# A change to a kernel

A Trainium2 kernel in raw Bass. Each change is traced through the code before it is run; then its result is given, and at the end why.

## The inputs

From the reference program:

~~~python
kernel_name = 'mk_adaln_attn_ffn_d1_seqx_r8_e2ea29'
~~~

The reference program's inputs, by name, type and shape:

~~~text
x: float32 [8, 128, 128]
fside_BxSxS_0: float32 [8, 128, 128]
itok_B_18_1004: int32 [8]
condB_tauraws: float32 [8]
cond_256: float32 [8, 32]
condB_bn2: float32 [8]
cond_1024: float32 [8, 128]
L0_cond_Wq: float32 [128, 128]
L0_cond_bq: float32 [128]
L0_cond_Wk: float32 [128, 128]
L0_cond_bk: float32 [128]
L0_cond_Wv: float32 [128, 128]
L0_cond_bv: float32 [128]
L0_cond_Wo: float32 [128, 128]
L0_cond_bo: float32 [128]
L0_cond_b_prev: float32 [1, 1, 128]
L0_cond_b_self: float32 [1, 1, 128]
L0_attn_wq: float32 [128, 128]
L0_attn_wkv: float32 [256, 128]
L0_attn_wo: float32 [128, 128]
L0_attn_gamma: float32 [128]
L0_attn_beta: float32 [128]
L0_cond2_tau_ctx: float32 []
L0_cond2_Wg: float32 [128, 256]
L0_cond2_bg: float32 [128]
L0_cond2_Wn1: float32 [32, 128]
L0_cond2_bn1: float32 [32]
L0_cond2_Wsoma: float32 [128, 128]
L0_cond2_bsoma: float32 [128]
L0_cond2_Wtemp: float32 [128, 128]
L0_cond2_btemp: float32 [128]
L0_cond2_Wout: float32 [128, 128]
L0_cond2_gamma: float32 [128]
L0_cond2_beta: float32 [128]
L0_ffn_W1: float32 [8, 128, 512]
L0_ffn_b1: float32 [8, 512]
L0_ffn_W2: float32 [8, 512, 128]
L0_ffn_b2: float32 [8, 128]
L0_ffn_Wr: float32 [128, 8]
L0_ffn_br: float32 [8]
~~~

## The kernel

This version passes the check below. Parts that the changes do not touch are left out, as marked.

~~~python
from contextlib import ExitStack
import concourse.bass as bass
from concourse import mybir
ALU = mybir.AluOpType
ACT = mybir.ActivationFunctionType
AX = mybir.AxisListType
F32 = mybir.dt.float32
BF16 = mybir.dt.bfloat16
I32 = mybir.dt.int32
U32 = mybir.dt.uint32
def fused_layer(nc, A, out):
    NB, T, D = A["x"].shape
    H = 16
    DH = D // H
    G = H // 4
    HALF = NB // 2
    HT = HALF * T
    NT = NB * T
    WINDOW = 16
    NE, _, FF = A["L0_ffn_W1"].shape
    FC = FF // 128
    ND = A["cond_1024"].shape[0]
    NH1 = A["cond_256"].shape[1]
# ... lines 24 to 34 left out
    with ctx:
        sb = lambda name, shape, dt=F32: ctx.enter_context(nc.sbuf_tensor("t_" + name, shape, dt))
        sem = lambda name: ctx.enter_context(nc.semaphore(name))
# ... lines 38 to 51 left out
        cols = sb("cols", [128, 12])
        BQ, BK, BPREV, BSELF, BO, BSOMA, BTEMP, BN1 = range(8)
        ecols = sb("ecols", [128, 2])
        x_tok = sb("x_tok", [128, NB, D])
        ROW = 2 * D + 2
        GATE, TOKEN = 2 * D, 2 * D + 1
        rows = sb("rows", [128, NB, ROW])
        z, x1 = rows[:, :, 0:D], rows[:, :, D:2 * D]
# ... lines 60 to 88 left out
        wB = sb("wB", [128, 3, D])
# ... lines 90 to 92 left out
        mv = sb("mv", [128, NB, 2])
        rstd = sb("rstd", [128, NB])
# ... lines 95 to 100 left out
        wC = sb("wC", [128, 6, D])
        wn1T = sb("wn1T", [128, NH1])
        wn2T = sb("wn2T", [NH1, ND])
        bg_bc = sb("bg_bc", [128, D])
        bn2_bc = sb("bn2_bc", [128, ND])
        blend = sb("blend", [128, ND, D])
        bl_small = sb("bl_small", [128, D])
        tau = sb("tau", [128, ND + 1])
        tau2 = sb("tau2", [128, ND + 1])
        diff = sb("diff", [128, 128])
        ema = sb("ema", [128, ND + 1, 128])
        gamma2 = sb("gamma2", [128, D])
        beta2 = sb("beta2", [128, D])
        x1T = xT
        ctxT = s2T
        mod = sb("mod", [128, NB, ND])
# ... lines 117 to 122 stand in the diff
        br_bc = sb("br_bc", [128, NE])
        b_parts = sb("b_parts", [NE, 3, D], BF16)
        lg = sb("lg", [128, NB, NE])
# ... lines 126 to 148 left out
        q_room = flat(Qs_all, "p a h t -> p (a h t)").bitcast(F32)
        k_room = flat(Ks_all, "p a h t -> p (a h t)").bitcast(F32)
        v_room = flat(v_pad, "p b h e -> p (b h e)")
        t_room = flat(tokA, "p b a c -> p (b a c)")
# ... lines 153 to 162 stand in the diff
        wgate = cut3(v_room, 0, NB, D)
        hsT = cut3(v_room, NB * D, 2, FF)
        ys = cut3(v_room, NB * D + 2 * FF, TILES, D)
# ... lines 166 to 172 left out
        ps = [ctx.enter_context(nc.psum_tensor(f"ps{i}", [128, 512], F32)) for i in range(8)]
# ... lines 174 to 176 left out
        UNITS = G * NB
        PD = 1
# ... lines 179 to 182 left out
        Y0, QK, VW = 2, 3, 6
        HANDOFF = [half * HALF * G + HALF * G - 1 + LAG_OUT for half in range(2)]
# ... lines 185 to 190 stand in the diff
                 ("trX_1", 5), ("qT_1", 0), ("kT_1", 1)]
        order += [("tok_0", 6), ("tok_1", 7), ("tok_2", 4), ("tok_3", 5), ("vp_0", 2)]
        alternating = []
        for t in range(TURNS):
            if t in TOK_AT:
                alternating += [f"tok_{TOK_AT[t]}"]
# ... lines 197 to 203 stand in the diff
                u = t - lag
                if 0 <= u < UNITS and u % G == G - 1:
                    alternating += [f"{name}_{u // G}"]
            alternating += [f"y0T_{half}" for half in handoff(t, Y0)]
# ... lines 208 to 216 stand in the diff
        for name, bank in order:
            job[name] = (bank, served[bank])
            served[bank] += 1
        misc_full = [sem(f"bank_full{i}") for i in range(8)]
        misc_read = [sem(f"bank_read{i}") for i in range(8)]
        bank_of = lambda name: ps[job[name][0]]
        def job_wait_free(eng, name):
            bank, n = job[name]
            if n:
                eng.wait_ge(misc_read[bank], n)
        def job_full(ins, name):
            ins.then_inc(misc_full[job[name][0]], 1)
        def job_wait_full(eng, name):
            eng.wait_ge(misc_full[job[name][0]], job[name][1] + 1)
        def job_read(ins, name):
            ins.then_inc(misc_read[job[name][0]], 1)
        def job_wait_read(eng, name):
            eng.wait_ge(misc_read[job[name][0]], job[name][1] + 1)
# ... lines 235 to 261 left out
        ld_wb, ld_wcr, ld_c, ld_f, ld_brow = sem("ld_wb"), sem("ld_wcr"), sem("ld_c"), sem("ld_f"), sem("ld_brow")
        ld_tau, ld_braw, ld_g1, ld_blend = sem("ld_tau"), sem("ld_braw"), sem("ld_g1"), sem("ld_blend")
        sb_full, sb_read = sem("sb_full"), sem("sb_read")
        wo_padded = sem("wo_padded")
        stats_ready = sem("stats_ready")
        mv_ready, rstd_ready = sem("mv_ready"), sem("rstd_ready")
        x1_ready, xb_ready = sem("x1_ready"), sem("xb_ready")
# ... lines 269 to 274 stand in the diff
        mod_sig, mod_ready = sem("mod_sig"), sem("mod_ready")
        Gd_ready, Gp_ready, G_used, ema_full, ema_read = sem("Gd_ready"), sem("Gp_ready"), sem("G_used"), sem("ema_full"), sem("ema_read")
        sg_ready, z_ready = sem("sg_ready"), sem("z_ready")
# ... lines 278 to 288 left out
        half_of = lambda b: b // HALF
        bc_mid = lambda ap, n: ap.unsqueeze(1).broadcast_to([ap.shape[0], n, ap.shape[1]])
        bc_last = lambda ap, n: ap.unsqueeze(2).broadcast_to([ap.shape[0], ap.shape[1], n])
        block = ctx.enter_context(nc.Block())
        @block.sync
        def _(sp):
            col = lambda a: a.rearrange("(p o) -> p o", o=1)
# ... lines 296 to 339 left out
            sp.dma_start(beta1[:], A["L0_attn_beta"].partition_broadcast(128)).then_inc(ld_g1, 16)
            sp.dma_start(wc_raw[:, 0:2, :], A["L0_cond2_Wg"].rearrange("e (a c) -> e a c", a=2)).then_inc(ld_wcr, 16)
            for i, n in enumerate(("Wsoma", "Wtemp", "Wout")):
                sp.dma_start(wc_raw[:, 2 + i, :], A[f"L0_cond2_{n}"]).then_inc(ld_wcr, 16)
            sp.dma_start(wn1_raw[:], A["L0_cond2_Wn1"]).then_inc(ld_wcr, 16)
            sp.dma_start(wn2_raw[:], A["cond_256"]).then_inc(ld_wcr, 16)
            sp.dma_start(b1_raw[:], A["L0_ffn_b1"].rearrange("e (c p) -> (e c) p", p=128)).then_inc(ld_wcr, 16)
            for dst, n in ((bg_bc, "L0_cond2_bg"), (bn2_bc, "condB_bn2"), (gamma2, "L0_cond2_gamma"),
                           (beta2, "L0_cond2_beta"), (br_bc, "L0_ffn_br")):
                sp.dma_start(dst[:], A[n].partition_broadcast(128)).then_inc(ld_c, 16)
            sp.dma_start(cols[:, BSOMA:BSOMA + 1], col(A["L0_cond2_bsoma"])).then_inc(ld_c, 16)
# ... lines 351 to 356 stand in the diff
            sp.dma_start(b_dram.rearrange("q e f -> e q f"), b_parts[:]).then_inc(b_out, 16)
            for half in range(2):
                sp.wait_ge(s2_full, G * HALF * (half + 1))
                sp.dma_start(Qs[RMASK:R0, half], bc_mid(ones_row[:, HT:2 * HT], H)).then_inc(stack_in[half], 16)
# ... lines 361 to 365 left out
            sp.dma_start(W1[:], A["L0_ffn_W1"].rearrange("e d f -> d e f")).then_inc(ld_f, 16)
            sp.dma_start(W2[:], A["L0_ffn_W2"].rearrange("e (k p) d -> p e k d", p=128)).then_inc(ld_f, 16)
# ... lines 368 to 373 left out
        def _(pool):
            steps = [0]
            def link(ins):
                steps[0] += 1
                ins.then_inc(pool_step, 1)
                pool.wait_ge(pool_step, steps[0])
# ... lines 380 to 391 left out
            def zero_values(half):
                bs = slice(half * HALF, half * HALF + HALF)
# ... lines 394 to 421 left out
            pool.tensor_tensor(blend[:], blend[:], bc_mid(bl_small[:], ND), ALU.mult).then_inc(blend_ready, 1)
# ... lines 423 to 428 left out
            pool.tensor_tensor(b_parts[:, 2, :], b_rest[:], b_parts[:, 1, :], ALU.subtract).then_inc(b_split, 1)
            pool.wait_ge(ema_exp, 1)
            pool.affine_select(ema[:], ema[:], pattern=[[0, ND + 1], [1, 128]], compare_op=ALU.is_ge,
                               fill=0.0, base=0, channel_multiplier=-1).then_inc(ema_ready, 1)
# ... lines 433 to 438 stand in the diff
                                    base=0, channel_multiplier=-1))
            link(pool.iota(em8[:], pattern=[[1, NE]], base=-NE, channel_multiplier=0,
# ... lines 441 to 455 left out
            def inverse_std(n, bs):
                pool.wait_ge(mv_ready, HALF * (n + 1))
                link(pool.tensor_scalar(rstd[:, bs], mv[:, bs, 1], EPS, None, ALU.add))
                pool.tensor_tensor(rstd[:, bs], rstd[:, bs], mhalf[:, bs], ALU.pow).then_inc(rstd_ready, 1)
            inverse_std(0, slice(0, HALF))
            inverse_std(1, slice(HALF, NB))
            for b in range(NB):
                k = b % 2
                pool.wait_ge(gated_ready, half_of(b) + 1)
                pool.wait_ge(mod_ready, half_of(b) + 1)
                if b >= 2:
                    pool.wait_ge(G_used, b - 1)
                ds = slice(ND - PD, ND)
# ... lines 469 to 476 stand in the diff
            pool.wait_ge(token_no, 1)
            pool.wait_ge(z_zeroed, 16)
            for b in range(NB):
                pool.indirect_dma_start(out=z_dram, out_offset=bass.IndirectOffsetOnAxis(slot[:, b:b + 1], 0),
                                        in_=rows[:, b, :], in_offset=None).then_inc(z_out, 16)
            for i in range(TILES):
                pool.wait_ge(y_read, i + 1)
                pool.indirect_dma_start(
                    out=out.rearrange("b s c -> (b s) c"),
                    out_offset=bass.IndirectOffsetOnAxis(zs[:, i, TOKEN:TOKEN + 1].bitcast(U32), 0),
                    in_=ys[:, i, :], in_offset=None, bounds_check=NT - 1, oob_is_err=False).then_inc(y_out, 16)
            pool.wait_ge(y_out, 16 * TILES)
        @block.tensor
        def _(pe):
            def transposes(name, src, count, wait=None):
                job_wait_free(pe, name)
                for i in range(count):
                    m = pe.transpose(bank_of(name)[:, i * 128:(i + 1) * 128], src(i), ident[:])
                job_full(m, name)
# ... lines 496 to 507 left out
            def project_q(half):
                cs = slice(half * HT, half * HT + HT)
                job_wait_read(pe, f"trS2_{half}")
                dense(f"qT_{half}", w_dh[:, 0, :], s2T[:, cs], HT)
            def project_k(half):
                cs = slice(half * HT, half * HT + HT)
                job_wait_read(pe, f"trX_{half}")
                dense(f"kT_{half}", w_dh[:, 1, :], xT[:, cs], HT)
            def project_tok(b):
                dense(f"tok_{b}", s2T[:, b * T:(b + 1) * T], wqkv[:].rearrange("p a b -> p (a b)"), 3 * D)
            def four_batches(name, half, src, rhs):
                job_wait_free(pe, name)
                for i in range(HALF):
# ... lines 521 to 526 stand in the diff
                u = b * G + g
                if u == 0:
                    job_wait_read(pe, "qT_1")
                    job_wait_read(pe, "kT_1")
                if b % HALF == 0 and g == 0:
                    pe.wait_ge(rows_in[half_of(b)], 32)
                    pe.wait_ge(stack_in[half_of(b)], 16 * 2 * NSLOT)
# ... lines 534 to 569 left out
            def wide(name, lhsT, rhs):
                dense(name, lhsT, rhs, HT)
# ... lines 572 to 581 left out
            def weight_job(i):
                if i == 1:
                    pe.wait_ge(ld_wb, 16 * 6)
                    transposes("wB", lambda k: w_raw[:, k, :], 3)
                if i == 2:
                    pe.wait_ge(wo_padded, 1)
                    transposes("wO", lambda k: wo_rp[:, 4 * k:4 * k + 4, :].rearrange("p a b -> p (a b)"), 4)
# ... lines 589 to 594 stand in the diff
                    pe.transpose(bank[:, 0:128], wc_raw[:, 4, :], ident[:])
                    pe.transpose(bank[:, 128:128 + NH1], wn1_raw[:], ident[0:NH1, 0:NH1])
                    pe.transpose(bank[0:NH1, 160:160 + ND], wn2_raw[:], ident[0:ND, 0:ND])
                    job_full(pe.transpose(bank[:, 256:256 + NE * FC], b1_raw[:], ident[0:NE * FC, 0:NE * FC]), "wC2")
# ... lines 599 to 603 left out
            job_wait_free(pe, "bcols")
# ... lines 605 to 619 left out
            def window_scores(b, g):
# ... lines 621 to 629 left out
                bank = ps[u % 4]
# ... lines 631 to 645 left out
            def window_out(b):
                pe.wait_ge(pv_read, NB + b + 1)
                if b == 0:
                    job_wait_read(pe, "wO")
                name = f"y_{b}"
                job_wait_free(pe, name)
                o = bank_of(name)[:, 0:D]
                pe.matmul(o, attnT[:, b * T:(b + 1) * T], wo[:], start=True, stop=False)
# ... lines 654 to 659 stand in the diff
                if t in TOK_AT:
# ... lines 661 to 692 left out
                    project_window_y(half)
# ... lines 694 to 745 stand in the diff
                if b == NB - 2:
                    output_of(0)
# ... lines 748 to 759 stand in the diff
            bank = bank_of("rank")
# ... lines 761 to 804 left out
        def _(act):
            def split_high(name, which, n, bias=None):
# ... lines 807 to 811 left out
                bank = bank_of(name)
                add = {} if bias is None else {"bias": bias}
# ... lines 814 to 829 left out
            def evac_y0T(half):
# ... lines 831 to 834 left out
                job_read(act.activation(y0T[:, half * HT:half * HT + HT], bank_of(name)[:, :], ACT.Identity,
                                        bias=cols[:, BO:BO + 1]), name)
# ... lines 837 to 842 left out
            def window_weights(u):
                act.wait_ge(sb_full, u + 1)
                act.wait_ge(pv_done, UNITS + u - 2)
                act.activation(P[:, (UNITS + u) % 3, :], ps[u % 4][:, :], ACT.Sigmoid, scale=SCALE).then_inc(sb_read, 1)
            def window_pv(b):
                act.wait_ge(pv_done, G * (NB + b + 1))
                if b >= 2:
                    job_wait_full(act, f"y_{b-2}")
# ... lines 851 to 856 stand in the diff
                    act.wait_ge(sshift_ready, b + 1)
                    act.activation(w_self[:, b, :], sshift[:, b, :], ACT.Exp, scale=SCALE).then_inc(wself_ready, 1)
# ... lines 859 to 862 left out
                if 0 <= u < UNITS and u % G == G - 1:
                    b = u // G
                    act.wait_ge(pv_done, G * (b + 1))
# ... lines 866 to 876 stand in the diff
                d = t - EMA_AT
                if 0 <= d <= ND:
                    m = act.activation(ema[:, d, :], diff[:], ACT.Exp, scale=tau2[:, d:d + 1])
                    if d == ND:
                        m.then_inc(ema_exp, 1)
                if t == EMA_AT + 2:
                    act.wait_ge(blend_sub, 1)
                    act.activation(blend[:], blend[:], ACT.Exp).then_inc(blend_exp, 1)
# ... lines 885 to 892 left out
                if 0 <= u < UNITS and u % G == G - 1:
                    b = u // G
                    job_wait_full(act, f"attnT_{b}")
                    job_read(act.copy(attnT[:, b * T:(b + 1) * T], bank_of(f"attnT_{b}")[:, 0:T]), f"attnT_{b}")
                for half in handoff(t, Y0):
                    evac_y0T(half)
# ... lines 899 to 941 stand in the diff
                act.wait_ge(h_full, n + 1)
                if n >= 2:
                    act.wait_ge(y_full, n - 1)
                for c in range(FC):
                    cs = slice(c * 128, (c + 1) * 128)
# ... lines 947 to 949 left out
        def _(dve):
            counts = {}
            def link(ins, s=dve_step):
                counts[id(s)] = counts.get(id(s), 0) + 1
                ins.then_inc(s, 1)
                dve.wait_ge(s, counts[id(s)])
# ... lines 956 to 974 left out
            def v_prev(half):
                name = f"vp_{half}"
                bs = slice(half * HALF, half * HALF + HALF)
# ... lines 978 to 1004 left out
            job_wait_full(dve, "bcols")
            link_job(dve.tensor_copy(ecols[:], bank_of("bcols")[:, 0:2]), "bcols")
            job_wait_full(dve, "bbc")
# ... lines 1008 to 1013 left out
            def self_scores(half):
# ... lines 1015 to 1020 stand in the diff
                dve.tensor_reduce(mx[:, b, 4 * g:4 * g + 4], S1B[u % 2][:, :].rearrange("p (j t) -> p j t", j=4),
                                  AX.X, ALU.max).then_inc(s1_read, 1)
            def shift(b):
# ... lines 1024 to 1026 left out
                dve.tensor_tensor(sshift[:, b, :], s_self[:, b, :], negm[:, b, :], ALU.add).then_inc(sshift_ready, 1)
# ... lines 1028 to 1047 left out
            def weight_copies(i):
                if i == 1:
                    job_wait_full(dve, "wB")
                    bank = bank_of("wB")
# ... lines 1052 to 1055 left out
                    link_job(dve.tensor_copy(wB[:, 2, :].rearrange(hd, d=DH), kv[:, :, DH:]), "wB")
                if i == 2:
                    job_wait_full(dve, "wO")
                    link_job(dve.tensor_copy(woT[:].rearrange("p g c -> p (g c)"), bank_of("wO")[:, :]), "wO")
                if i == 2:
                    dve.wait_ge(tau_exp, 2)
                    link(dve.scalar_tensor_tensor(tau2[:], tau[:], -1.0, tau2[:], ALU.mult, ALU.subtract), tau_ready)
                    dve.wait_ge(ld_blend, 16)
                    dve.tensor_reduce(bl_small[:], blend[:].rearrange("p d c -> p c d"), AX.X, ALU.max).then_inc(blend_max, 1)
                if i == 3:
# ... lines 1066 to 1071 stand in the diff
                    job_wait_full(dve, "wC2")
                    bank = bank_of("wC2")
                    dve.tensor_copy(wC[:, 4, :], bank[:, 0:128])
                    dve.tensor_copy(wn1T[:], bank[:, 128:128 + NH1])
                    dve.tensor_copy(wn2T[:], bank[0:NH1, 160:160 + ND])
                    job_read(dve.tensor_copy(b1T[:].rearrange("p e c -> p (e c)"), bank[:, 256:256 + NE * FC]), "wC2")
            def window_v(half):
                name = f"bv_{half}"
                job_wait_full(dve, name)
# ... lines 1081 to 1085 left out
            def statistics(src, b, n):
                dve.bn_stats(stats[:, b, :], src).then_inc(stats_ready, 1)
                dve.wait_ge(stats_ready, n + 1)
                dve.bn_aggr(mv[:, b, :], stats[:, b, :]).then_inc(mv_ready, 1)
            def norm_half(n, buf, half, gamma, into, addend, done):
                bs = slice(half * HALF, half * HALF + HALF)
                dve.wait_ge(rstd_ready, n + 1)
                for b in range(half * HALF, half * HALF + HALF):
                    m = dve.tensor_scalar(buf[:, b, :], buf[:, b, :], mv[:, b, 0:1], rstd[:, b:b + 1],
                                          ALU.subtract, ALU.mult)
                link(m)
                link(dve.tensor_tensor(buf[:, bs, :], buf[:, bs, :], bc_mid(gamma[:], HALF), ALU.mult))
                link(dve.tensor_tensor(into[:, bs, :], buf[:, bs, :], addend, ALU.add), done)
            def residual(b):
# ... lines 1100 to 1103 left out
                job_wait_full(dve, name)
                link_job(dve.tensor_tensor(x1[:, b, :], bank_of(name)[:, 0:D], bo_bc[:], ALU.add), name)
                statistics(x1[:, b, :], b, b)
# ... lines 1107 to 1112 stand in the diff
                    if t % G == G - 1 and t >= G:
                        shift(t // G)
# ... lines 1115 to 1119 left out
                    self_scores(0)
                if t == G - 1:
# ... lines 1122 to 1130 stand in the diff
                    self_scores(1)
                    v_prev(1)
# ... lines 1133 to 1142 left out
                for step in range(3):
                    u = t - LAG_PVTR - step
                    if 0 <= u < UNITS and u % G == G - 1:
                        normalise(u // G, step)
# ... lines 1147 to 1212 stand in the diff
            link(dve.tensor_tensor(cand[:], lg[:], bc_last(lgm[:], NE), ALU.is_equal))
            link(dve.tensor_tensor(cand[:], cand[:], bc_mid(em8[:], NB), ALU.mult))
            link(dve.tensor_reduce(emin[:], cand[:], AX.X, ALU.min))
            onehot = onehotb[:, NB:]
            dve.tensor_tensor(onehot, cand[:], bc_last(emin[:], NE), ALU.is_equal).then_inc(onehot_ready, 1)
            dve.wait_ge(gexp_ready, 1)
            link(dve.tensor_reduce(gsum[:], gexp[:], AX.X, ALU.add))
            dve.reciprocal(rows[:, :, GATE], gsum[:]).then_inc(gate_ready, 1)
            job_wait_full(dve, "rank")
            bank = bank_of("rank")
# ... lines 1223 to 1272 left out
~~~

## The check

Each version is built for the chip and then run in the instruction-level simulator with its race detector on. The run must end, and the outputs must be finite and agree with the reference within bounds. A version can fail by a data race, a semaphore race, a deadlock, NaN or inf, wrong values, a read of memory that it has not written, or a refusal by the build. The simulator fills memory that was never written with NaN and refuses most reads of bytes that still belong to an earlier tile.

## Change 1, to the kernel above

~~~diff
--- before.py
+++ after.py
@@ -117,6 +117,9 @@
         tempT = attnT
         somaT = y0T
         wr = sb("wr", [128, NE])
+        wr_g = sb("wr_g", [128, NE])
+        gb2 = sb("gb2", [128, 2])
+        mean_mat = sb("mean_mat", [128, 128])
         b1_raw = sb("b1_raw", [NE * FC, 128])
         b1T = sb("b1T", [128, NE, FC])
         b1_tile = sb("b1_tile", [128, 2, FC])
@@ -153,10 +156,10 @@
         cut3 = lambda room, at, n, m: room[:, at:at + n * m].rearrange("p (n m) -> p n m", n=n)
         Gb = q_room[:, 0:2 * ND * D].rearrange("p (k d c) -> p k d c", k=2, d=ND)
         at = 2 * ND * D
-        gateT, h1T, zT = (q_room[:, at + i * NT:at + (i + 1) * NT] for i in range(3))
+        gateT, h1T, oT = (q_room[:, at + i * NT:at + (i + 1) * NT] for i in range(3))
         h1T = h1T[0:NH1]
         at += 3 * NT
-        o_sb = cut3(q_room, at, NB, D)
+        o_raw = cut3(q_room, at, NB, D)
         zs = cut3(q_room, 0, TILES, ROW)
         W1 = cut3(k_room, 0, NE, FF)
         W2 = k_room[:, NE * FF:NE * (FF + FC * D)].rearrange("p (e k d) -> p e k d", e=NE, k=FC)
@@ -185,6 +188,7 @@
         WINDOW_AT = UNITS + LAG_VALUES
         LAG_WVALUES, LAG_WOUT = 2, 5
         TURNS = WINDOW_AT + UNITS + LAG_WOUT
+        FRONT_AT = WINDOW_AT + HALF * G - 1 + LAG_WOUT + 6
         def handoff(t, step):
             return [half for half in range(2) if t == HANDOFF[half] + step]
         order = [("trS2_0", 6), ("trX_0", 7), ("bcols", 0), ("bbc", 1), ("qT_0", 2), ("kT_0", 3), ("trS2_1", 4),
@@ -197,7 +201,7 @@
             if t == VP_AT:
                 alternating += ["vp_1"]
             if t % G == 2:
-                alternating += {1: ["wB"], 2: ["wO"], 3: ["wC1"], 4: ["wC2"]}.get(t // G, [])
+                alternating += {1: ["wB"], 2: ["wO"], 3: ["wC1"], 4: ["wC2"], 6: ["wR"]}.get(t // G, [])
             alternating += [f"{name}_{half}" for half in handoff(t, QK) for name in ("bq", "bk")]
             alternating += [f"bv_{half}" for half in handoff(t, VW)]
             for lag, name in ((LAG_PVTR, "pvtr"), (LAG_OUT, "attnT")):
@@ -208,9 +212,11 @@
             u = t - WINDOW_AT - LAG_WOUT
             if 0 <= u < UNITS and u % G == G - 1:
                 alternating += [f"y_{u // G}"]
-        for half in "01":
-            alternating += [f"{stage}_{half}" for stage in ("x1T", "ctxT", "h1", "gate", "soma", "mod")]
-        alternating += ["tg_0", "o_0", "tg_1", "o_1", "zT_0", "lg_0", "zT_1", "lg_1", "rank"]
+            alternating += {FRONT_AT: ["x1T_0"], FRONT_AT + 1: ["ctxT_0"], FRONT_AT + 2: ["h1_0"],
+                            FRONT_AT + 3: ["gate_0"]}.get(t, [])
+        alternating += ["mod_0", "x1T_1", "ctxT_1", "h1_1", "soma_0", "gate_1", "mod_1", "soma_1",
+                        "tg_0", "o_0", "tg_1", "o_1"]
+        alternating += ["oT_0", "lg_0", "oT_1", "lg_1", "rank"]
         order += [(name, 6 + n % 2) for n, name in enumerate(alternating)]
         job = {}
         served = [0] * 8
@@ -269,6 +275,7 @@
         band_ready = sem("band_ready")
         ema_ready, tau_ready, diff_ready, ema_exp = sem("ema_ready"), sem("tau_ready"), sem("diff_ready"), sem("ema_exp")
         tau_abs, tau_exp = sem("tau_abs"), sem("tau_exp")
+        wrg_ready, mean_ready = sem("wrg_ready"), sem("mean_ready")
         blend_max, blend_sum, blend_inv = sem("blend_max"), sem("blend_sum"), sem("blend_inv")
         blend_sub, blend_exp, blend_ready = sem("blend_sub"), sem("blend_exp"), sem("blend_ready")
         gate_sig, gated_ready = sem("gate_sig"), sem("gated_ready")
@@ -351,6 +358,8 @@
             sp.dma_start(cols[:, BTEMP:BTEMP + 1], col(A["L0_cond2_btemp"])).then_inc(ld_c, 16)
             sp.dma_start(cols[0:NH1, BN1:BN1 + 1], col(A["L0_cond2_bn1"])).then_inc(ld_c, 16)
             sp.dma_start(wr[:], A["L0_ffn_Wr"]).then_inc(ld_c, 16)
+            sp.dma_start(gb2[:, 0:1], col(A["L0_cond2_gamma"])).then_inc(ld_c, 16)
+            sp.dma_start(gb2[:, 1:2], col(A["L0_cond2_beta"])).then_inc(ld_c, 16)
             sp.wait_ge(tile_zero, 1)
             sp.dma_start(z_dram.rearrange("(i p) c -> p i c", p=128), bc_mid(empty_row[:], TILES)).then_inc(z_zeroed, 16)
             sp.wait_ge(b_split, 3)
@@ -433,6 +442,7 @@
             pool.wait_ge(ld_g1, 32)
             job_wait_full(pool, "trX_1")
             pool.tensor_tensor(xb[:], x_tok[:], bc_mid(beta1[:], NB), ALU.add).then_inc(xb_ready, 1)
+            pool.memset(mean_mat[:], 1.0 / D).then_inc(mean_ready, 1)
             link(pool.memset(onehotb[:, 0:NB], 0.0))
             link(pool.memset(onesb[:], 1.0))
             link(pool.affine_select(trib[:], onesb[:], pattern=[[1, 128]], compare_op=ALU.is_gt, fill=0.0,
@@ -469,8 +479,19 @@
                 link(pool.tensor_tensor(Gb[:, k, ds, :], bc_mid(wgate[:, b, :], PD), blend[:, ds, :], ALU.mult))
                 pool.tensor_tensor(Gb[:, k, ds, :], Gb[:, k, ds, :], bc_last(mod[:, b, ds], D), ALU.mult)\
                     .then_inc(Gp_ready, 1)
+            def norm_z(half):
+                bs = slice(half * HALF, half * HALF + HALF)
+                pool.wait_ge(rstd_ready, 3 + half)
+                for b in range(half * HALF, half * HALF + HALF):
+                    m = pool.tensor_scalar(z[:, b, :], o_raw[:, b, :], mv[:, b, 0:1], rstd[:, b:b + 1],
+                                           ALU.subtract, ALU.mult)
+                link(m)
+                link(pool.tensor_tensor(z[:, bs, :], z[:, bs, :], bc_mid(gamma2[:], HALF), ALU.mult))
+                pool.tensor_tensor(z[:, bs, :], z[:, bs, :], bc_mid(beta2[:], HALF), ALU.add).then_inc(z_ready, 1)
             inverse_std(2, slice(0, HALF))
+            norm_z(0)
             inverse_std(3, slice(HALF, NB))
+            norm_z(1)
             pool.wait_ge(slot_ready, 1)
             pool.wait_ge(gate_ready, 1)
             pool.wait_ge(z_ready, 2)
@@ -521,6 +542,14 @@
                     b = half * HALF + i
                     m = pe.matmul(bank_of(name)[:, i * D:(i + 1) * D], src[:, b * T:(b + 1) * T], rhs, start=True, stop=True)
                 job_full(m, name)
+            def router_job():
+                pe.wait_ge(wrg_ready, 1)
+                pe.wait_ge(mean_ready, 1)
+                job_wait_free(pe, "wR")
+                bank = bank_of("wR")
+                pe.matmul(bank[:, 0:NE], mean_mat[:], wr_g[:], start=True, stop=True)
+                m = pe.matmul(bank[:, NE:2 * NE], gb2[:, 1:2].broadcast_to([128, 128]), wr[:], start=True, stop=True)
+                job_full(m, "wR")
             def stacked(stack, b, h):
                 return stack[:, half_of(b), h, (b % HALF) * T:(b % HALF + 1) * T]
             def scores_max(b, g):
@@ -589,6 +618,8 @@
                 if i == 3:
                     pe.wait_ge(ld_wcr, 16 * 7)
                     transposes("wC1", lambda k: wc_raw[:, k, :], 4)
+                if i == 6:
+                    router_job()
                 if i == 4:
                     job_wait_free(pe, "wC2")
                     bank = bank_of("wC2")
@@ -654,6 +685,54 @@
                 for g in range(G):
                     m = pe.matmul(o, pv_sb[:, b % 2, g * T:(g + 1) * T], woT[:, g, :], start=False, stop=(g == G - 1))
                 job_full(m, name)
+            def by_batch(name, half, lhsT, rhs, n):
+                job_wait_free(pe, name)
+                for i in range(HALF):
+                    b = half * HALF + i
+                    for k in range(len(lhsT)):
+                        m = pe.matmul(bank_of(name)[:, i * n:(i + 1) * n], lhsT[k](b), rhs[k], start=(k == 0),
+                                      stop=(k == len(lhsT) - 1))
+                job_full(m, name)
+            tok = lambda src: lambda b: src[:, b * T:(b + 1) * T]
+            def transpose_x1(half):
+                pe.wait_ge(x1_ready, half + 1)
+                transposes(f"x1T_{half}", lambda i: x1[:, half * HALF + i, :], 4)
+            def context(half):
+                if half == 0:
+                    pe.wait_ge(ema_ready, 1)
+                by_batch(f"ctxT_{half}", half, [lambda b: x1[:, b, :]], [ema[:, 0, :]], T)
+            def hidden(half):
+                if half == 0:
+                    job_wait_read(pe, "wC1")
+                    job_wait_read(pe, "wC2")
+                job_wait_read(pe, f"x1T_{half}")
+                name = f"h1_{half}"
+                job_wait_free(pe, name)
+                job_full(pe.matmul(bank_of(name)[0:NH1, :], wn1T[:], x1T[:, half * HT:half * HT + HT],
+                                   start=True, stop=True), name)
+            def input_gate(half):
+                job_wait_read(pe, f"ctxT_{half}")
+                by_batch(f"gate_{half}", half, [tok(x1T), tok(ctxT)], [wC[:, 0, :], wC[:, 1, :]], D)
+            def modulation(half):
+                job_wait_read(pe, f"h1_{half}")
+                by_batch(f"mod_{half}", half, [tok(h1T)], [wn2T[:]], ND)
+            def soma(half):
+                wide(f"soma_{half}", wC[:, 2, :], x1T[:, half * HT:half * HT + HT])
+            def traces(b):
+                pe.wait_ge(Gd_ready, b + 1)
+                pe.wait_ge(Gp_ready, b + 1)
+                if b == 0:
+                    pe.wait_ge(sb_read, UNITS)
+                for d in range(ND):
+                    m = pe.matmul(ps[half_of(b)][:, (b % HALF) * T:(b % HALF + 1) * T], Gb[:, b % 2, d, :],
+                                  ema[:, 1 + d, :], start=(d == 0), stop=(d == ND - 1))
+                m.then_inc(G_used, 1)
+            def gate_of(half):
+                pe.wait_ge(ema_read, half + 1)
+                wide(f"tg_{half}", wC[:, 3, :], tempT[:, half * HT:half * HT + HT])
+            def output_of(half):
+                pe.wait_ge(sg_ready, half + 1)
+                by_batch(f"o_{half}", half, [tok(gateT)], [wC[:, 4, :]], D)
             for t in range(TURNS):
                 if t < UNITS:
                     scores_max(t // G, t % G)
@@ -694,52 +773,25 @@
                 u = t - WINDOW_AT - LAG_WOUT
                 if 0 <= u < UNITS and u % G == G - 1:
                     window_out(u // G)
-            def by_batch(name, half, lhsT, rhs, n):
-                job_wait_free(pe, name)
-                for i in range(HALF):
-                    b = half * HALF + i
-                    for k in range(len(lhsT)):
-                        m = pe.matmul(bank_of(name)[:, i * n:(i + 1) * n], lhsT[k](b), rhs[k], start=(k == 0),
-                                      stop=(k == len(lhsT) - 1))
-                job_full(m, name)
-            tok = lambda src: lambda b: src[:, b * T:(b + 1) * T]
-            def ema_front(half):
-                hs_ = slice(half * HT, half * HT + HT)
-                pe.wait_ge(x1_ready, half + 1)
-                transposes(f"x1T_{half}", lambda i: x1[:, half * HALF + i, :], 4)
-                if half == 0:
-                    pe.wait_ge(ema_ready, 1)
-                by_batch(f"ctxT_{half}", half, [lambda b: x1[:, b, :]], [ema[:, 0, :]], T)
-                if half == 0:
-                    job_wait_read(pe, "wC1")
-                    job_wait_read(pe, "wC2")
-                job_wait_read(pe, f"x1T_{half}")
-                name = f"h1_{half}"
-                job_wait_free(pe, name)
-                job_full(pe.matmul(bank_of(name)[0:NH1, :], wn1T[:], x1T[:, hs_], start=True, stop=True), name)
-                job_wait_read(pe, f"ctxT_{half}")
-                by_batch(f"gate_{half}", half, [tok(x1T), tok(ctxT)], [wC[:, 0, :], wC[:, 1, :]], D)
-                wide(f"soma_{half}", wC[:, 2, :], x1T[:, hs_])
-                job_wait_read(pe, f"h1_{half}")
-                by_batch(f"mod_{half}", half, [tok(h1T)], [wn2T[:]], ND)
-            def traces(b):
-                pe.wait_ge(Gd_ready, b + 1)
-                pe.wait_ge(Gp_ready, b + 1)
-                if b == 0:
-                    pe.wait_ge(sb_read, UNITS)
-                for d in range(ND):
-                    m = pe.matmul(ps[half_of(b)][:, (b % HALF) * T:(b % HALF + 1) * T], Gb[:, b % 2, d, :],
-                                  ema[:, 1 + d, :], start=(d == 0), stop=(d == ND - 1))
-                m.then_inc(G_used, 1)
-            def gate_of(half):
-                pe.wait_ge(ema_read, half + 1)
-                wide(f"tg_{half}", wC[:, 3, :], tempT[:, half * HT:half * HT + HT])
-            def output_of(half):
-                pe.wait_ge(sg_ready, half + 1)
-                by_batch(f"o_{half}", half, [tok(gateT)], [wC[:, 4, :]], D)
-            ema_front(0)
-            ema_front(1)
-            for b in range(NB):
+                if t == FRONT_AT:
+                    transpose_x1(0)
+                if t == FRONT_AT + 1:
+                    context(0)
+                if t == FRONT_AT + 2:
+                    hidden(0)
+                if t == FRONT_AT + 3:
+                    input_gate(0)
+            modulation(0)
+            transpose_x1(1)
+            context(1)
+            hidden(1)
+            soma(0)
+            traces(0)
+            input_gate(1)
+            traces(1)
+            modulation(1)
+            soma(1)
+            for b in range(2, NB):
                 traces(b)
                 if b == HALF:
                     gate_of(0)
@@ -748,12 +800,10 @@
             gate_of(1)
             output_of(1)
             for half in range(2):
-                pe.wait_ge(z_ready, half + 1)
-                transposes(f"zT_{half}", lambda i: z[:, half * HALF + i, :], 4)
-                job_wait_read(pe, f"zT_{half}")
-                if half == 0:
-                    pe.wait_ge(ld_c, 16 * 9)
-                by_batch(f"lg_{half}", half, [tok(zT)], [wr[:]], NE)
+                job_wait_read(pe, f"o_{half}")
+                transposes(f"oT_{half}", lambda i: o_raw[:, half * HALF + i, :], 4)
+                job_wait_read(pe, f"oT_{half}")
+                by_batch(f"lg_{half}", half, [tok(oT)], [wr_g[:]], NE)
             pe.wait_ge(onehot_ready, 1)
             pe.wait_ge(rank_consts, 1)
             job_wait_free(pe, "rank")
@@ -851,6 +901,26 @@
                 else:
                     job_wait_full(act, f"pvtr_{NB-2+b}")
                 act.copy(pv_sb[:, b % 2, :], PVB[b % 2][:, :]).then_inc(pv_read, 1)
+            def evac(name, dst, rows=128):
+                job_wait_full(act, name)
+                job_read(act.copy(dst, bank_of(name)[0:rows, 0:HT]), name)
+            cut = lambda buf, half: buf[:, half * HT:half * HT + HT]
+            def gelu(name, buf, rows, bias, half):
+                job_wait_full(act, name)
+                job_read(act.activation(cut(buf, half), bank_of(name)[0:rows, :], ACT.Gelu,
+                                        bias=cols[0:rows, bias:bias + 1]), name)
+            def gate_sigmoid(half):
+                bs = slice(half * HALF, half * HALF + HALF)
+                job_wait_read(act, f"gate_{half}")
+                act.activation(wgate[:, bs, :], wgate[:, bs, :], ACT.Sigmoid).then_inc(gate_sig, 1)
+            def mod_sigmoid(half):
+                bs = slice(half * HALF, half * HALF + HALF)
+                job_wait_read(act, f"mod_{half}")
+                act.activation(mod[:, bs, :], mod[:, bs, :], ACT.Sigmoid).then_inc(mod_sig, 1)
+            act.wait_ge(tau_abs, 1)
+            act.activation(tau2[:], tau2[:], ACT.Exp, scale=-1.0).then_inc(tau_exp, 1)
+            act.wait_ge(tau_exp, 1)
+            act.activation(tau2[:], tau2[:], ACT.Ln, bias=1.0).then_inc(tau_exp, 1)
             for t in range(TURNS):
                 if t >= G and t % G == 0 and t <= UNITS:
                     b = t // G - 1
@@ -866,11 +936,6 @@
                     if b >= 2:
                         job_wait_full(act, f"pvtr_{b-2}")
                     act.copy(pv_sb[:, b % 2, :], PVB[b % 2][:, :]).then_inc(pv_read, 1)
-                if t == G + 2:
-                    act.wait_ge(tau_abs, 1)
-                    act.activation(tau2[:], tau2[:], ACT.Exp, scale=-1.0).then_inc(tau_exp, 1)
-                    act.wait_ge(tau_exp, 1)
-                    act.activation(tau2[:], tau2[:], ACT.Ln, bias=1.0).then_inc(tau_exp, 1)
                 if t == EMA_AT:
                     act.wait_ge(tau_ready, 1)
                     act.wait_ge(diff_ready, 1)
@@ -899,43 +964,36 @@
                 u = t - WINDOW_AT - LAG_WVALUES - 1
                 if 0 <= u < UNITS and u % G == G - 1:
                     window_pv(u // G)
-            def evac(name, dst, rows=128):
-                job_wait_full(act, name)
-                job_read(act.copy(dst, bank_of(name)[0:rows, 0:HT]), name)
-            cut = lambda buf, half: buf[:, half * HT:half * HT + HT]
-            def front(half):
-                evac(f"x1T_{half}", cut(x1T, half))
-                evac(f"ctxT_{half}", cut(ctxT, half))
-                if half == 0:
-                    act.wait_ge(ld_c, 16 * 9)
-                name = f"h1_{half}"
-                job_wait_full(act, name)
-                job_read(act.activation(cut(h1T, half), bank_of(name)[0:NH1, :], ACT.Gelu,
-                                        bias=cols[0:NH1, BN1:BN1 + 1]), name)
-                name = f"soma_{half}"
-                job_wait_full(act, name)
-                job_read(act.activation(cut(somaT, half), bank_of(name)[:, :], ACT.Gelu,
-                                        bias=cols[:, BSOMA:BSOMA + 1]), name)
-                bs = slice(half * HALF, half * HALF + HALF)
-                job_wait_read(act, f"gate_{half}")
-                act.activation(wgate[:, bs, :], wgate[:, bs, :], ACT.Sigmoid).then_inc(gate_sig, 1)
-                job_wait_read(act, f"mod_{half}")
-                act.activation(mod[:, bs, :], mod[:, bs, :], ACT.Sigmoid).then_inc(mod_sig, 1)
-            def back(half):
+                if t == FRONT_AT:
+                    act.wait_ge(ld_c, 16 * 11)
+                    evac("x1T_0", cut(x1T, 0))
+                if t == FRONT_AT + 1:
+                    evac("ctxT_0", cut(ctxT, 0))
+                if t == FRONT_AT + 4:
+                    gate_sigmoid(0)
+            for half in range(2):
+                if half == 1:
+                    evac("x1T_1", cut(x1T, 1))
+                    evac("ctxT_1", cut(ctxT, 1))
+                gelu(f"h1_{half}", h1T, NH1, BN1, half)
+                if half == 1:
+                    for k in range(2):
+                        if k == 1:
+                            gate_sigmoid(1)
+                            mod_sigmoid(1)
+                        gelu(f"soma_{k}", somaT, 128, BSOMA, k)
+                else:
+                    mod_sigmoid(0)
+            for half in range(2):
                 act.wait_ge(G_used, HALF * (half + 1))
                 act.copy(cut(tempT, half), ps[half][:, :]).then_inc(ema_read, 1)
                 name = f"tg_{half}"
                 job_wait_full(act, name)
                 job_read(act.activation(cut(gateT, half), bank_of(name)[:, :], ACT.Sigmoid,
                                         bias=cols[:, BTEMP:BTEMP + 1]), name)
-            front(0)
-            front(1)
-            back(0)
-            evac("o_0", o_sb[:, 0:HALF, :].rearrange("p b c -> p (b c)"))
-            back(1)
-            evac("o_1", o_sb[:, HALF:NB, :].rearrange("p b c -> p (b c)"))
+                evac(f"o_{half}", o_raw[:, half * HALF:half * HALF + HALF, :].rearrange("p b c -> p (b c)"))
             for half in range(2):
-                evac(f"zT_{half}", cut(zT, half))
+                evac(f"oT_{half}", cut(oT, half))
             act.wait_ge(lgm_sub, 1)
             act.activation(gexp[:], gexp[:], ACT.Exp).then_inc(gexp_ready, 1)
             for n in range(TILES):
@@ -1015,6 +1073,9 @@
                 bs = slice(half * HALF, half * HALF + HALF)
                 link(dve.tensor_tensor(prod[:], tokA[:, bs, 0, :], tokA[:, bs, 1, :], ALU.mult))
                 link(dve.tensor_reduce(s_self[:, bs, :], prod[:].rearrange("p b (h d) -> p b h d", d=DH), AX.X, ALU.add))
+            dve.wait_ge(ld_tau, 32)
+            link(dve.scalar_tensor_tensor(tau2[:], tau[:], -1.0, tau[:], ALU.mult, ALU.max), tau_abs)
+            link(dve.tensor_scalar(tau[:], tau[:], 0.0, None, ALU.max))
             def row_max(b, g):
                 u = b * G + g
                 dve.wait_ge(s1_full, u + 1)
@@ -1066,6 +1127,12 @@
                     job_wait_full(dve, "wC1")
                     link_job(dve.tensor_copy(wC[:, 0:4, :].rearrange("p g c -> p (g c)"), bank_of("wC1")[:, :]), "wC1")
                 if i == 6:
+                    job_wait_full(dve, "wR")
+                    dve.tensor_tensor(br_bc[:], bank_of("wR")[:, NE:2 * NE], br_bc[:], ALU.add)
+                    job_read(dve.tensor_tensor(wr_g[:], wr_g[:], bank_of("wR")[:, 0:NE], ALU.subtract), "wR")
+                if i == 5:
+                    dve.wait_ge(ld_c, 16 * 11)
+                    dve.tensor_scalar(wr_g[:], wr[:], gb2[:, 0:1], None, ALU.mult).then_inc(wrg_ready, 1)
                     dve.wait_ge(blend_sum, 1)
                     dve.reciprocal(bl_small[:], bl_small[:]).then_inc(blend_inv, 1)
                 if i == 4:
@@ -1107,6 +1174,41 @@
                 if b == HALF - 1 or b == NB - 1:
                     half = half_of(b)
                     norm_half(half, x1, half, gamma1, x1, xb[:, half * HALF:half * HALF + HALF, :], x1_ready)
+            def gate_sums(half):
+                name = f"gate_{half}"
+                bs = slice(half * HALF, half * HALF + HALF)
+                job_wait_full(dve, name)
+                job_read(dve.tensor_tensor(wgate[:, bs, :], bank_of(name)[:, :].rearrange("p (b c) -> p b c", b=HALF),
+                                           bc_mid(bg_bc[:], HALF), ALU.add), name)
+            def mod_sums(half):
+                bs = slice(half * HALF, half * HALF + HALF)
+                name = f"mod_{half}"
+                job_wait_full(dve, name)
+                job_read(dve.tensor_tensor(mod[:, bs, :], bank_of(name)[:, 0:HALF * ND].rearrange("p (b c) -> p b c", b=HALF),
+                                           bc_mid(bn2_bc[:], HALF), ALU.add), name)
+            def gated_inputs(half):
+                bs = slice(half * HALF, half * HALF + HALF)
+                dve.wait_ge(gate_sig, half + 1)
+                dve.tensor_tensor(wgate[:, bs, :], wgate[:, bs, :], x1[:, bs, :], ALU.mult).then_inc(gated_ready, 1)
+            def modulate(half):
+                bs = slice(half * HALF, half * HALF + HALF)
+                dve.wait_ge(mod_sig, half + 1)
+                dve.tensor_scalar(mod[:, bs, :], mod[:, bs, :], 0.5, None, ALU.add).then_inc(mod_ready, 1)
+            def blended(b):
+                if b % HALF == 0:
+                    dve.wait_ge(gated_ready, half_of(b) + 1)
+                    dve.wait_ge(mod_ready, half_of(b) + 1)
+                if b >= 2:
+                    dve.wait_ge(G_used, b - 1)
+                for d in range(ND - PD):
+                    m = dve.scalar_tensor_tensor(Gb[:, b % 2, d, :], wgate[:, b, :], mod[:, b, d:d + 1],
+                                                 blend[:, d, :], ALU.mult, ALU.mult)
+                m.then_inc(Gd_ready, 1)
+            def gated_soma(half):
+                cs = slice(half * HT, half * HT + HT)
+                job_wait_read(dve, f"tg_{half}")
+                job_wait_read(dve, f"soma_{half}")
+                dve.tensor_tensor(gateT[:, cs], gateT[:, cs], somaT[:, cs], ALU.mult).then_inc(sg_ready, 1)
             for t in range(TURNS + 1):
                 if t < UNITS:
                     row_max(t // G, t % G)
@@ -1122,9 +1224,6 @@
                     shift(0)
                 if t == G:
                     v_prev(0)
-                    dve.wait_ge(ld_tau, 32)
-                    link(dve.scalar_tensor_tensor(tau2[:], tau[:], -1.0, tau[:], ALU.mult, ALU.max), tau_abs)
-                    link(dve.tensor_scalar(tau[:], tau[:], 0.0, None, ALU.max))
                 if t - 1 in TOK_AT:
                     token_major(TOK_AT[t - 1])
                 if t == VP_AT + 1:
@@ -1147,66 +1246,39 @@
                 u = t - WINDOW_AT - LAG_WOUT - 1
                 if 0 <= u < UNITS and u % G == G - 1:
                     residual(u // G)
-            def gate_sums(half):
-                name = f"gate_{half}"
-                bs = slice(half * HALF, half * HALF + HALF)
-                job_wait_full(dve, name)
-                job_read(dve.tensor_tensor(wgate[:, bs, :], bank_of(name)[:, :].rearrange("p (b c) -> p b c", b=HALF),
-                                           bc_mid(bg_bc[:], HALF), ALU.add), name)
-                name = f"mod_{half}"
-                job_wait_full(dve, name)
-                job_read(dve.tensor_tensor(mod[:, bs, :], bank_of(name)[:, 0:HALF * ND].rearrange("p (b c) -> p b c", b=HALF),
-                                           bc_mid(bn2_bc[:], HALF), ALU.add), name)
-            def gated_inputs(half):
-                bs = slice(half * HALF, half * HALF + HALF)
-                dve.wait_ge(gate_sig, half + 1)
-                dve.tensor_tensor(wgate[:, bs, :], wgate[:, bs, :], x1[:, bs, :], ALU.mult).then_inc(gated_ready, 1)
-                dve.wait_ge(mod_sig, half + 1)
-                dve.tensor_scalar(mod[:, bs, :], mod[:, bs, :], 0.5, None, ALU.add).then_inc(mod_ready, 1)
+                if t == FRONT_AT + 4:
+                    dve.wait_ge(ld_c, 16 * 11)
+                    gate_sums(0)
+                if t == FRONT_AT + 6:
+                    gated_inputs(0)
+            mod_sums(0)
+            modulate(0)
             dve.wait_ge(blend_ready, 1)
-            def blended(b):
-                if b % HALF == 0:
-                    dve.wait_ge(gated_ready, half_of(b) + 1)
-                    dve.wait_ge(mod_ready, half_of(b) + 1)
-                if b >= 2:
-                    dve.wait_ge(G_used, b - 1)
-                for d in range(ND - PD):
-                    m = dve.scalar_tensor_tensor(Gb[:, b % 2, d, :], wgate[:, b, :], mod[:, b, d:d + 1],
-                                                 blend[:, d, :], ALU.mult, ALU.mult)
-                m.then_inc(Gd_ready, 1)
-            def gated_soma(half):
-                cs = slice(half * HT, half * HT + HT)
-                job_wait_read(dve, f"tg_{half}")
-                job_wait_read(dve, f"soma_{half}")
-                dve.tensor_tensor(gateT[:, cs], gateT[:, cs], somaT[:, cs], ALU.mult).then_inc(sg_ready, 1)
-            dve.wait_ge(ld_c, 16 * 9)
-            gate_sums(0)
-            gated_inputs(0)
             for b in range(NB):
                 blended(b)
                 if b == 1:
                     gate_sums(1)
+                    mod_sums(1)
                 if b == 2:
                     gated_inputs(1)
+                    modulate(1)
                 if b == HALF + 1:
                     gated_soma(0)
             def statistics_z(half):
                 job_wait_read(dve, f"o_{half}")
                 for b in range(half * HALF, half * HALF + HALF):
-                    statistics(o_sb[:, b, :], b, NB + b)
-            def norm_z(half):
-                norm_half(2 + half, o_sb, half, gamma2, z, bc_mid(beta2[:], HALF), z_ready)
+                    statistics(o_raw[:, b, :], b, NB + b)
             statistics_z(0)
             gated_soma(1)
-            norm_z(0)
             statistics_z(1)
-            norm_z(1)
             for half in range(2):
                 name = f"lg_{half}"
                 bs = slice(half * HALF, half * HALF + HALF)
                 job_wait_full(dve, name)
+                dve.wait_ge(rstd_ready, 3 + half)
                 link_job(dve.tensor_tensor(lg[:, bs, :], bank_of(name)[:, 0:HALF * NE].rearrange("p (b c) -> p b c", b=HALF),
-                                           bc_mid(br_bc[:], HALF), ALU.add), name)
+                                           bc_last(rstd[:, bs], NE), ALU.mult), name)
+            link(dve.tensor_tensor(lg[:], lg[:], bc_mid(br_bc[:], NB), ALU.add))
             dve.wait_ge(rank_consts, 1)
             link(dve.tensor_reduce(lgm[:], lg[:], AX.X, ALU.max))
             dve.tensor_tensor(gexp[:], lg[:], bc_last(lgm[:], NE), ALU.subtract).then_inc(lgm_sub, 1)
~~~

### Trace

1. Hunks in order.
   - New SBUF tiles `wr_g`, `gb2` and `mean_mat`. `zT` becomes `oT` and `o_sb` becomes `o_raw`, at the same offsets.
   - `FRONT_AT` is added. The job list on banks 6/7 gains "wR", and x1T_0, ctxT_0, h1_0 and gate_0 move into the turn loop. The tail order changes.
   - Semaphores `wrg_ready` and `mean_ready` are added, with two more DMAs on `ld_c`.
   - GpSimd gets the `mean_mat` memset and `norm_z`.
   - TensorE gets `router_job`. `ema_front` is split into parts: half 0 partly in the loop, half 1 and the rest after it. Logits are taken from `oT` with `wr_g`.
   - ScalarE runs the tau activations before its loop. Evacuations of x1T_0 and ctxT_0 and the gate sigmoid of half 0 move into the loop. The h1_0 Gelu, the mod sigmoid and the soma Gelus come after it.
   - VectorE gets tau work before its loop, wR handling in `weight_copies`, split gate/mod sums, and logits scaled by `rstd`.

2. Sizes. `H = 16` gives `G = 4`. `transposes(f"x1T_{half}", lambda i: x1[:, half * HALF + i, :], 4)` covers one half with four batches, so HALF = 4 and NB = 8. UNITS = 32. Write W for `WINDOW_AT`. `LAG_WVALUES, LAG_WOUT = 2, 5`, so TURNS = W + 37 and FRONT_AT = W + 16 - 1 + 5 + 6 = W + 26.

3. Count of `ld_c`. Five broadcasts, BSOMA, BTEMP, BN1 and `wr` make 9. The two `gb2` columns make 11. The waits are `16 * 11`, the full total, so partial completions cannot satisfy them. Closed.

4. Does hoisting tau create a cycle? ScalarE waits `tau_abs` before its loop. VectorE raises it through `link(..., tau_abs)` before its own loop, after `ld_tau` reaches 32. The printed VectorE code between needs nothing from the hoisted ScalarE lines. VectorE's `tau_exp` wait for 2 comes at weight copy 2, later than both activations. No cycle here.

5. Router job. VectorE writes `wr_g` at i == 5 and raises `wrg_ready`. TensorE waits for that and for `mean_ready`, then fills "wR". VectorE reads it at i == 6 into `br_bc` and `wr_g`. The moving operand `wr[:]` was loaded under the same `ld_c` wait that VectorE passed before `wrg_ready`. The call sites of `weight_copies` are left out; nothing is concluded from them.

6. Does TensorE issue jobs in the order in which the list numbers them? In one turn the list appends y first and the front job after; TensorE also calls `window_out` first and the front parts after. The tail list mod_0, x1T_1, ctxT_1, h1_1, soma_0, gate_1, mod_1, soma_1 matches modulation(0), transpose_x1(1), context(1), hidden(1), soma(0), input_gate(1), modulation(1), soma(1). The orders agree.

7. Banks of the jobs around the front. y_b is listed when t - W - 5 = 4b + 3. At FRONT_AT that value is 21. The list from there is:
   - W+26: x1T_0 at position k.
   - W+27: ctxT_0 at k+1.
   - W+28 (value 23): y_5 at k+2, then h1_0 at k+3.
   - W+29: gate_0 at k+4.
   - W+32 (value 27): y_6 at k+5.
   - W+36 (value 31): y_7 at k+6.
   - Then mod_0 at k+7.

   The pvtr, attnT, y0T, bq, bk and bv jobs follow the earlier attention units and the weight jobs end at t // G = 6. `(name, 6 + n % 2)` therefore puts ctxT_0, h1_0, y_6 and mod_0 on one bank, and x1T_0, y_5, gate_0 and y_7 on the other.

8. Are the early ones of these released in time? x1T_0 and ctxT_0 are evacuated by ScalarE at W+26 and W+27. y_5 is read by `residual(5)` on VectorE at W+29, before VectorE's `gate_sums(0)` at W+30. gate_0 thus gets its bank, and `gate_sigmoid(0)` on ScalarE at W+30 gets its read. These advance.

9. Is h1_0 released before y_6 needs its bank? TensorE calls `window_out(6)` at t = W+32. It runs `job_wait_free(pe, name)`, which is `eng.wait_ge(misc_read[bank], n)`. The n counts every earlier job on that bank, with h1_0 the last of them. The only printed reader of h1_0 is `gelu(f"h1_{half}", h1T, NH1, BN1, half)`, in the `for half in range(2)` after ScalarE's turn loop. So TensorE cannot pass turn W+32 until ScalarE has finished all its turns, through W+36.

10. Can ScalarE finish them while TensorE is held? ScalarE calls `window_pv` at u = t - W - 3. For u = 31 that is t = W+34, b = 7. It waits `act.wait_ge(pv_done, G * (NB + b + 1))` = 4 * 16 = 64, the last window value of all. TensorE produces the value of unit u with lag `LAG_WVALUES` = 2, so unit 31 falls in its turn W+33. The loop lines making that call are left out, but the lag constant and ScalarE's `- LAG_WVALUES - 1` fix the turn. By the end of values in turn W+32, units up to 30 are done and `pv_done` is 63.

11. The circle. TensorE at W+32 waits for the h1_0 read. That read stands behind ScalarE's loop. ScalarE at W+34 waits for `pv_done` 64. That value stands behind TensorE's turn W+32 on the same in-order matmul stream. The Trainium skill's TensorE page says that matmuls start and complete in program order and only weight loads are pulled ahead, so unit 31 cannot slip past. ScalarE's queue is strict FIFO on that page, so the Gelu cannot slip ahead either. No other engine raises either count: VectorE at W+33 waits for y_6 to be full in `residual(6)`. Two engines wait on each other on every schedule.

12. Remaining places. `modulation(0)` also needs the h1_0 read, but it lies after the loop and is never reached. `norm_z` on GpSimd reads `o_raw` after `rstd_ready` reaches 3 + half, which follows `mv_ready` over that half; it adds no earlier fault. `lg` waits for `rstd_ready` before reading `rstd`. All of this lies beyond the stall.

13. Weighing. The one fault found is independent of timing and comes in the window phase, before any output is written. Nothing printed shows a race or bad read earlier. The forecast is a deadlock: TensorE in `window_out(6)` on the bank held by h1_0, and ScalarE in `window_pv(7)` on `pv_done`. The unseen loop lines leave a small doubt.

Verdict before the run: it deadlocks (chance of passing: 5 in 100).

### Result

The version deadlocked.

~~~text
DeadlockException: Deadlock detected!
simulate(): machine quiescent with 54 timeline(s) still parked — deadlock:
  core 0 I-1842: parked on SemWait { wait: SyncWait { sync_type: semaphore, id: 114, ant_name: Some("bank_read6"), wait_mode: sem_ge_imm, wait_value: Some(24), wait_reg: None }, receive_overhead_ns: 29 }
  core 0 I-189: parked on SemWait { wait: SyncWait { sync_type: semaphore, id: 203, ant_name: Some("z_out"), wait_mode: sem_ge_imm, wait_value: Some(128), wait_reg: None }, receive_overhead_ns: 0 }
  core 0 I-291: parked on SemWait { wait: SyncWait { sync_type: semaphore, id: 165, ant_name: Some("mv_ready"), wait_mode: sem_ge_imm, wait_value: Some(8), wait_reg: None }, receive_overhead_ns: 35 }
[cut]
~~~

## Trying a fix

Steps 9 to 11 found this. The message's `bank_read6` wait for 24 fits TensorE's `window_out(6)` lacking the h1_0 read; `mv_ready` waiting for 8 and `z_out` for 128 follow downstream. The list is cut. ScalarE must read h1_0 inside its turn loop.

~~~diff
--- before.py
+++ after.py
@@ -970,4 +970,6 @@
                 if t == FRONT_AT + 1:
                     evac("ctxT_0", cut(ctxT, 0))
+                if t == FRONT_AT + 3:
+                    gelu("h1_0", h1T, NH1, BN1, 0)
                 if t == FRONT_AT + 4:
                     gate_sigmoid(0)
@@ -976,5 +978,5 @@
                     evac("x1T_1", cut(x1T, 1))
                     evac("ctxT_1", cut(ctxT, 1))
-                gelu(f"h1_{half}", h1T, NH1, BN1, half)
+                    gelu("h1_1", h1T, NH1, BN1, 1)
                 if half == 1:
                     for k in range(2):
~~~

TensorE fills h1_0 in turn `FRONT_AT + 2`; ScalarE now reads it one turn later, three turns before `window_out(6)`, and needs no later TensorE turn. The `ld_c` wait at `FRONT_AT` already covers the bias. The new risk is that `h1T` lies in `q_room`, over `Qs_all`, while window scores of the second half still run. Its half 0 likely falls in the finished first half of that buffer, so a pass is expected. Chance of passing: 86 in 100.

The patched version passed the check.

The run confirms that reading `h1_0` inside the loop removes the deadlock on the simulator; the patched version was not run on a chip. The patch cures the fault and keeps the order of jobs. It gives up a little freedom: ScalarE's window work after turn `FRONT_AT + 3` now stands behind that Gelu. That `h1T` half 0 lies in a finished half of `Qs_all` was a guess at left-out lines; the run reported no race there. The `h1_1` hunk takes out the old `h1_0` Gelu behind the loop and leaves `h1_1` in the same order.

## Why change 1 failed

When a job must wait for a bank, the reader of the bank's previous job must be reachable without that new job and without anything that TensorE issues after it. The rule comes from the code's semaphore counts, with the in-order matmuls and the FIFO ScalarE queue of the Trainium skill's TensorE page. In the kernel before the change, `ema_front` followed the loop, so no `y` job stood behind `h1_0`. A chip would hang too, since the waits can never be met (not run).

The trace in hindsight. The forecast was right. Steps 7, 9, 10 and 11 decided it, and they hold. Step 7 gave only relative positions; counting the printed `alternating` list, with `tok_4` to `tok_7` taken for the left-out `TOK_AT`, puts `y_6` at entry 44 from 0, on bank 6, with 24 jobs before it there (22 from that list, and `trS2_0` and `tok_0`).

Step 10 rested on lags in place of the left-out value calls, and step 5 left the `weight_copies` call sites open. The wait at 24 shows that the run got past the router job to `y_6`, which settles the doubt about earlier stalls. ScalarE's own wait is not in the printed message, but the patched version, which moves only ScalarE's read of `h1_0` in time, passed.

To carry over. When jobs on a rotating PSUM bank are moved into a software-pipelined loop, find for each one the turn in which its reader frees the bank, and check that the reader's in-order engine can reach that turn without the next job on that bank and without anything that TensorE issues after that job.
